# A change to a kernel

A Trainium2 kernel in raw Bass. Each change is traced through the code before it is run; then its result is given, and at the end why.

## The inputs

From the reference program:

~~~python
kernel_name = 'mk_cond_resid_d2_seqx_r8_0d1b16'
~~~

The reference program's inputs, by name, type and shape:

~~~text
x: float32 [8, 128, 512]
itok_Bx16_0_63: int32 [8, 16]
itok_B_207_1644: int32 [8]
itok_B_0_7: int32 [8]
L0_cond_Wq: float32 [4096, 512]
L0_cond_Wk: float32 [1024, 512]
L0_cond_Wv: float32 [1024, 512]
L0_cond_Wo: float32 [512, 4096]
L0_cond_q_norm_w: float32 [128]
L0_cond_k_norm_w: float32 [128]
L0_cond_k_cache: float32 [64, 32, 8, 128]
L0_cond_v_cache: float32 [64, 32, 8, 128]
L1_cond_W: float32 [512, 512]
L1_cond_Wr: float32 [8, 512]
L1_cond_A: float32 [8, 16, 512]
L1_cond_B: float32 [8, 512, 16]
~~~

## The kernel

This version passes the check below. Parts that the changes do not touch are left out, as marked.

~~~python
from contextlib import ExitStack
import numpy as np
import concourse.bass as bass
from concourse import mybir
F32 = mybir.dt.float32
F32R = mybir.dt.float32r
BF16 = mybir.dt.bfloat16
I32 = mybir.dt.int32
U32 = mybir.dt.uint32
ALU = mybir.AluOpType
ACT = mybir.ActivationFunctionType
AX_X = mybir.AxisListType.X
P = 128
B = 8
S = 128
HID = 512
D = 128
HALF = D // 2
HK = 8
REP = 4
PAGES, PSIZE, NPP = 64, 32, 16
L = PSIZE * NPP
KEYS = L + S
KT = KEYS // P
CT = L // P
KH = KEYS // 2
KC = HID // P
QW = REP * D
WW = QW + 2 * D
NH = REP + 1
G = HK * B
E, R = 8, 16
ER = E * R
WL = HID + ER + E
WLH = WL // 2
HB = B // 2
# ... lines 37 to 43 left out
C_IDENT = C_INVF + HALF
# ... lines 45 to 48 left out
I_BLOCK = 0
I_LEN = I_BLOCK + B * CT
I_LANG = I_LEN + B
I_END = I_LANG + B
TWO_PI = 2.0 * np.pi
# ... lines 54 to 62 stand in the diff
OP = REP * HID // B
MASK_AT = {0: [1], 1: [2], 2: [3, 4, 5], 3: [6, 7]}
W_AT = {2: [2], 3: [4], 4: [6]}
W_MID = {1: 0, 2: 1, 3: 3, 4: 5, 5: 7}
for n in range(B, HK * B):
    W_AT[n - 3] = [n]
WO_AT = {4: [0], 5: [1], 6: [3], 7: [5], 8: [7]}
WO_MID = {6: 2, 7: 4, 8: 6}
for n in range(B, (HK - 1) * B + 2):
    WO_AT[n + 1] = [n]
RING = 3
WARM = 20
TURN_X = {(B - 1, "QT"): 3, (B - 1, "KTC"): 4, (B - 1, "KTN"): 5}
SECOND = {(G - 2, "Q"): (0, 0), (G - 2, "KV"): (0, 1), (G - 1, "Q"): (1, 0), (G - 1, "KV"): (1, 1)}
def attention_lora(nc, xT, x, wqkv, wo, kv, normw, kpos, consts, ints, w1, wB, out):
    with ExitStack() as ctx:
        def sb(name, shape, dt=F32):
            return ctx.enter_context(nc.sbuf_tensor(name, shape, dt))
        def sem(name):
            return ctx.enter_context(nc.semaphore(name))
        xt_hi, xt_lo = sb("xt_hi", [P, 2, KC * S], F32R), sb("xt_lo", [P, 2, KC * S], F32R)
        w_raw = sb("w_raw", [P, RING, WP])
        w_hi, w_lo = sb("w_hi", [P, 2, KC * WW], F32R), sb("w_lo", [P, 2, KC * WW], F32R)
        wo_raw = sb("wo_raw", [P, RING, OP])
        wo_hi, wo_lo = sb("wo_hi", [P, 2, REP * HID], F32R), sb("wo_lo", [P, 2, REP * HID], F32R)
        xsplit = nc.dram_tensor("xsplit", (B, P, 2, KC * S), F32).ap()
        kv_raw = sb("kv_raw", [P, 2, CT, 2 * D])
        y = sb("y", [P, B, HID])
        mask = sb("mask", [P, B, KEYS], BF16)
# ... lines 92 to 99 left out
        rot = sb("rot", [P, NH, D])
        m2 = sb("m2", [P, NH, D])
        qt_hi, qt_lo = sb("qt_hi", [P, QW], F32R), sb("qt_lo", [P, QW], F32R)
        kt_hi, kt_lo = sb("kt_hi", [P, KEYS], F32R), sb("kt_lo", [P, KEYS], F32R)
        v_hi, v_lo = sb("v_hi", [P, KT, D], F32R), sb("v_lo", [P, KT, D], F32R)
        ps = sb("ps", [P, REP, KEYS])
        pt_hi, pt_lo = sb("pt_hi", [P, KT, REP, S], F32R), sb("pt_lo", [P, KT, REP, S], F32R)
        o_hi, o_lo = sb("o_hi", [P, REP * S], F32R), sb("o_lo", [P, REP * S], F32R)
        negmax = sb("negmax", [P, 2, REP])
        rowsum = sb("rowsum", [P, 2, REP])
        recip = sb("recip", [P, 2, REP])
# ... lines 111 to 119 left out
        blkf = sb("blkf", [P, B, CT])
        rows = sb("rows", [P, B, CT], I32)
# ... lines 122 to 132 left out
        ident = cst[:, C_IDENT:C_IDENT + P]
        def head_weights(h):
            return (w_hi[:, h % 2, :].rearrange("p (k n) -> p k n", k=KC),
                    w_lo[:, h % 2, :].rearrange("p (k n) -> p k n", k=KC))
        def split_cols(g):
            if 2 <= g < HB:
                return w_hi[:, 1, (g + 2) * KC * S:(g + 3) * KC * S], w_lo[:, 1, (g + 2) * KC * S:(g + 3) * KC * S]
            return xt_hi[:, g % 2, :], xt_lo[:, g % 2, :]
        def xt_tile(part, g, k):
            return split_cols(g)[part][:, k * S:(k + 1) * S]
        def final_x(b):
            if b < 2:
                return wo_hi[:, 0, (b + 1) * HID:(b + 2) * HID], wo_lo[:, 0, (b + 1) * HID:(b + 2) * HID]
            if b < 6:
                return w_hi[:, 1, b * KC * S:(b + 1) * KC * S], w_lo[:, 1, b * KC * S:(b + 1) * KC * S]
            return xt_hi[:, b % 2, :], xt_lo[:, b % 2, :]
# ... lines 149 to 152 left out
        def first_w(k):
            return (wr, u, rot, m2)[k][:].rearrange("p h d -> p (h d)")[:, 0:QW]
        first_kv = w_raw[:].rearrange("p r n -> p (r n)")[:, 0:KC * 2 * D].rearrange("p (k n) -> p k n", k=KC)
        first_wo = y[:, HB:B, :].rearrange("p b h -> p (b h)")
        ps_s = ctx.enter_context(nc.psum_tensor("ps_s", [P, 2, 2, 512], F32))
        ps_w = ctx.enter_context(nc.psum_tensor("ps_w", [P, NBANK, 512], F32))
# ... lines 159 to 161 left out
        s_w0 = [sem(f"first_wqkv{k}_landed") for k in range(KC)]
# ... lines 163 to 168 left out
        pe_q, pe_kv, pe_qt, pe_ktc, pe_ktn = sem("pe_q"), sem("pe_kv"), sem("pe_qt"), sem("pe_ktc"), sem("pe_ktn")
        pe_s, pe_t, pe_tn, pe_o, pe_y = sem("pe_s"), sem("pe_t"), sem("pe_tn"), sem("pe_o"), sem("pe_y")
        pe_xt, pe_ar, pe_half, pe_ht, pe_out = sem("pe_xt"), sem("pe_ar"), sem("pe_half"), sem("pe_ht"), sem("pe_out")
        a_xhi, a_whi, a_wohi = sem("a_xhi"), sem("a_whi"), sem("a_wohi")
        a_sincos, a_exp, a_q, a_kv, a_sq = sem("a_sincos"), sem("a_exp"), sem("a_q"), sem("a_kv"), sem("a_sq")
        a_qt, a_ktc, a_ktn, a_pt, a_norm, a_o = sem("a_qt"), sem("a_ktc"), sem("a_ktn"), sem("a_pt"), sem("a_norm"), sem("a_o")
        a_vhi, a_table, a_h, a_ge, a_ht = sem("a_vhi"), sem("a_table"), sem("a_h"), sem("a_ge"), sem("a_ht")
        d_tab, d_xlo, d_wlo, d_wolo, d_rows = sem("d_tab"), sem("d_xlo"), sem("d_wlo"), sem("d_wolo"), sem("d_rows")
        d_mask, d_bias, d_ang, d_ss, d_u, d_m2 = sem("d_mask"), sem("d_bias"), sem("d_ang"), sem("d_ss"), sem("d_u"), sem("d_m2")
        d_qt, d_ktc, d_ktn, d_max, d_pt = sem("d_qt"), sem("d_ktc"), sem("d_ktn"), sem("d_max"), sem("d_pt")
        d_recip, d_olo, d_y = sem("d_recip"), sem("d_olo"), sem("d_y")
# ... lines 180 to 184 left out
        def has(g):
            return 0 <= g < G
        def wait(eng, s, g, per=1, nth=None):
            count = g * per + (per if nth is None else nth)
            if g >= 0:
                eng.wait_ge(s, count)
# ... lines 191 to 220 stand in the diff
                    return
                if has(s + off):
                    wait(pe, freed, s + off, per, nth)
                    return
        def three_passes(out_ap, pairs, start=True, stop=True, before=None):
            n = len(pairs)
            last = None
            for k, (a_hi, a_lo, b_hi, b_lo) in enumerate(pairs):
                if before is not None:
# ... lines 230 to 232 left out
                last = nc.tensor.matmul(out_ap, a_lo, b_hi, start=False, stop=stop and k == n - 1)
            return last
        def final_turn_bank(c):
            return ps_s[:, 1, 0, :] if c < HB - 1 else ps_w[:, 2 + c % 2, :]
        def halves_bank(b, half):
            return bank("KV" if half else "Q") if b < 2 else ps_s[:, b % 2, half, :]
        def base_half(b, half):
            return (halves_bank(b, 1)[:, 0:HID - WLH], slice(WLH, HID)) if half else (halves_bank(b, 0)[:, 0:WLH], slice(0, WLH))
        def expert_bank(b):
            return halves_bank(b, 1)[:, HID - WLH:WLH]
        def result_bank(b):
            return (ps_w[:, 2, :], ps_w[:, 3, :], ps_w[:, 0, :], ps_s[:, 0, 1, :],
                    ps_w[:, 2, :], ps_w[:, 3, :], ps_s[:, 0, 0, :], ps_s[:, 1, 0, :])[b]
        kpos_stage = wo_raw[:].rearrange("p r n -> p (r n)")[:, 0:KEYS]
        def xt_stage(c):
            return by_chunk(y[:, c, :])
        def by_chunk(cols):
            return cols.rearrange("p (k s) -> p k s", k=KC)
# ... lines 251 to 253 left out
        def _(sp):
            def x_transposed(c):
                if c >= HB:
                    sp.wait_ge(d_wolo, c - HB + 1)
                cols = slice(c % HB * S, (c % HB + 1) * S)
                sp.dma_start(xt_stage(c), xT[c // HB].rearrange("p (k n) -> p k n", k=KC)[:, :, cols]
                             ).then_inc(s_xt[c % HB], 16)
            def keep_x(c):
                sp.wait_ge(a_xhi, c + 1)
                sp.wait_ge(d_xlo, c + 1)
# ... lines 264 to 272 left out
            def natural_x(half):
                sp.wait_ge(d_xlo, (half + 1) * HB)
                for j in range(HB):
                    sp.dma_start(y[:, half * HB + j, :], x[half * HB + j]).then_inc(s_y[j], 16)
# ... lines 277 to 281 left out
            def wo_load(n):
                if n == 0:
                    sp.wait_ge(d_mask, B)
                if n >= RING:
                    sp.wait_ge(d_wolo, REP + n - RING + 1)
# ... lines 287 to 290 left out
            w0 = wqkv[0].rearrange("p (k n) -> p k n", k=KC)
# ... lines 292 to 294 left out
            for c in range(2):
                k = slice(c * KC // 2, (c + 1) * KC // 2)
                sp.dma_start(first_kv[:, k, :], w0[:, k, QW:WW]).then_inc(s_w0kv[c], 16)
            for k in range(KC):
# ... lines 299 to 308 left out
            for s in range(G):
# ... lines 310 to 317 left out
                for n in W_AT.get(s + 1, ()):
# ... lines 319 to 321 left out
                elif s == 1:
# ... lines 323 to 332 left out
                for n in WO_AT.get(s + 1, ()):
# ... lines 334 to 341 left out
        def _(pool):
# ... lines 343 to 348 left out
            def gather_dma(g):
# ... lines 350 to 352 left out
                for t in range(CT):
# ... lines 354 to 364 left out
            def times_cosine(g):
                wait(pool, d_u, g)
                wait(pool, pe_ktn, g - 1)
                nc.gpsimd.tensor_tensor(rot[:].rearrange("p h (t d) -> p (h t) d", t=2),
# ... lines 369 to 371 left out
            def step(s):
                g1 = s + 1
                if has(g1):
                    inverse_norms(g1)
                    wait(pool, p_rstd, g1)
                    wait(pool, d_u, g1 - 1)
                    nc.gpsimd.tensor_tensor(wr[:], nw[:], rstd[:].unsqueeze(2).to_broadcast([P, NH, D]),
                                            ALU.mult).then_inc(p_wr, 1)
                    times_cosine(g1)
                    wait(pool, p_m1, g1 - 1)
                    wait(pool, d_m2, g1)
                    for a, c in ((0, HALF), (HALF, 0)):
                        nc.gpsimd.tensor_tensor(rot[:, :, a:a + HALF], rot[:, :, a:a + HALF],
                                                m2[:, :, c:c + HALF], ALU.add).then_inc(p_rot, 1)
                if has(s):
                    cached, new = kv_raw[:, s % 2, :, D:2 * D], raw[:, s % 2, QW + D:WW]
                    wait(pool, a_vhi, s, 2)
                    nc.gpsimd.tensor_tensor(v_lo[:, 0:CT, :], cached, v_hi[:, 0:CT, :].bitcast(F32), ALU.subtract).then_inc(p_v, 1)
                    nc.gpsimd.tensor_tensor(v_lo[:, CT, :], new, v_hi[:, CT, :].bitcast(F32), ALU.subtract).then_inc(p_v, 1)
# ... lines 391 to 406 left out
        def _(act):
            def split_x(c):
# ... lines 409 to 412 left out
                nc.scalar.activation(by_chunk(split_cols(c)[0]), xt_stage(c), ACT.Copy).then_inc(a_xhi, 1)
            def w_split(n):
                h = n // B + 1
                if n % B == 0:
                    wait(act, pe_q, B * (h - 1) - 1)
                elif n % B == 1:
                    wait(act, pe_kv, B * (h - 1) - 1)
                elif n == B - 3:
                    act.wait_ge(pe_kv, HB)
                    act.wait_ge(s_xkept[0], 64)
                    act.wait_ge(s_xkept[1], 64)
                act.wait_ge(s_wraw[n % RING], 16 * (n // RING + 1))
                c = w_piece(n)
                nc.scalar.activation(w_hi[:, h % 2, c], w_raw[:, n % RING, 0:c.stop - c.start], ACT.Copy).then_inc(a_whi, 1)
            def wo_split(n):
                h = n // B + 1
                if n % B == 0:
                    wait(act, pe_y, B * (h - 1) - 1)
                act.wait_ge(s_woraw[n % RING], 16 * (n // RING + 1))
                nc.scalar.activation(wo_hi[:, h % 2, wo_piece(n)], wo_raw[:, n % RING, :], ACT.Copy).then_inc(a_wohi, 1)
            def first_wo_split(h):
# ... lines 434 to 436 left out
                nc.scalar.activation(wo_hi[:, 0, c], first_wo[:, c], ACT.Copy).then_inc(a_wohi, 1)
            def expert_products(b):
# ... lines 439 to 444 left out
                elif b < B - 2:
                    act.wait_ge(d_base, 2 * b + 1)
                nc.scalar.activation(hflat[:, b * ER:(b + 1) * ER], expert_bank(b)[:, 0:ER], ACT.Copy).then_inc(a_h, 1)
# ... lines 448 to 451 left out
            def cosines():
                absang = ps[:, 1, 0:B * HALF].rearrange("p (b d) -> p b d", b=B)
                nc.scalar.activation(cos[:], absang, ACT.Sin, bias=halfpi[:, 0:1], scale=-1.0).then_inc(a_sincos, 1)
            def turn_x(s, unit):
# ... lines 456 to 462 stand in the diff
                    act.wait_ge(pe_y, G - B)
                elif c == 2:
                    act.wait_ge(pe_kv, G)
                nc.scalar.activation(final_x(c)[0], final_turn_bank(c), ACT.Copy).then_inc(a_xhi, 1)
            def queries(g):
                wait(act, pe_q, g)
                wait(act, d_u, g - 2)
                nc.scalar.activation(raw[:, g % 2, 0:QW], query_bank(g), ACT.Copy).then_inc(a_q, 1)
            def keys_values(g):
                wait(act, pe_kv, g)
                wait(act, p_v, g - 2, 2)
                nc.scalar.activation(raw[:, g % 2, QW:WW], keys_values_bank(g)[:, 0:2 * D], ACT.Copy).then_inc(a_kv, 1)
            def squares(g):
                wait(act, a_kv, g)
                wait(act, a_q, g)
# ... lines 478 to 480 left out
                    act.wait_ge(d_wlo, SPLITS)
                elif g == 1:
                    act.wait_ge(d_cos, 1)
                nc.scalar.activation((wr if g == 0 else u)[:].rearrange("p h d -> p (h d)"), raw[:, g % 2, 0:QW + D],
# ... lines 485 to 497 stand in the diff
                    wait(act, d_max, s, 4, h + 1)
                    nc.scalar.activation(ps[:, h, :], ps[:, h, :], ACT.Exp, bias=negmax[:, s % 2, h:h + 1], scale=-1.0,
                                         accum_out=rowsum[:, s % 2, h:h + 1]).then_inc(a_exp, 1)
                def norm(h):
                    wait(act, d_recip, s, 4, h + 1)
                    nc.scalar.activation(ps[:, h, :], ps[:, h, :], ACT.Copy, scale=recip[:, s % 2, h:h + 1]).then_inc(a_norm, 1)
                def probs(h):
                    wait(act, pe_t, s, 4, h + 1)
# ... lines 506 to 512 stand in the diff
                elif s == 1:
                    first_wo_split(2)
                if has(s):
                    exps(0)
# ... lines 517 to 523 left out
                if has(g2):
                    queries(g2)
# ... lines 526 to 529 left out
                        split_x(s + 3)
                    exps(2)
                    norm(2)
                if has(s - 1):
                    wait(act, pe_o, s - 1)
# ... lines 535 to 548 stand in the diff
                        wo_split(WO_MID[s])
                    exps(3)
# ... lines 551 to 573 stand in the diff
                    expert_products(s - (G - 2))
            act.wait_ge(p_init, 2)
            nc.scalar.activation(unused[:], mhalf[:, 0:1], ACT.Sin).then_inc(a_table, 1)
            wh = head_weights(0)[0]
            def first_kv_high(c):
                act.wait_ge(s_w0kv[c], 16)
                k = slice(c * KC // 2, (c + 1) * KC // 2)
                nc.scalar.activation(wh[:, k, QW:WW], first_kv[:, k, :], ACT.Copy).then_inc(a_whi, 1)
# ... lines 582 to 584 left out
            for k in range(KC):
                act.wait_ge(s_w0[k], 16)
                nc.scalar.activation(wh[:, k, 0:QW], first_w(k), ACT.Copy).then_inc(a_whi, 1)
            keys_values(0)
# ... lines 589 to 596 left out
            keys_values(1)
            act.wait_ge(d_rot, 2)
            wait(act, p_rstd, 0)
            for h in range(2):
                nc.scalar.activation(rot[:, h, :], rot[:, h, :], ACT.Copy, scale=rstd[:, h:h + 1]).then_inc(a_scaled, 1)
            cached_keys(0)
            turned_queries(0)
# ... lines 604 to 611 left out
            def gated(c):
                act.wait_ge(pe_ht, c + 1)
                nc.scalar.activation(pt_hi[:, c, :, :].rearrange("p h q -> p (h q)"), ps_w[:, c, :], ACT.Copy).then_inc(a_ht, 1)
# ... lines 615 to 626 left out
        def _(dve):
            def low(out_ap, full, hi):
                return nc.vector.tensor_tensor(out_ap, full, hi.bitcast(F32), ALU.subtract)
            def w_split(n):
                dve.wait_ge(a_whi, SPLITS + n + 1)
                h, c = n // B + 1, w_piece(n)
                low(w_lo[:, h % 2, c], w_raw[:, n % RING, 0:c.stop - c.start], w_hi[:, h % 2, c]).then_inc(d_wlo, 1)
            def wo_split(n):
                dve.wait_ge(a_wohi, REP + n + 1)
                h, c = n // B + 1, wo_piece(n)
                low(wo_lo[:, h % 2, c], wo_raw[:, n % RING, :], wo_hi[:, h % 2, c]).then_inc(d_wolo, 1)
            def first_wo_split(h):
                dve.wait_ge(a_wohi, h + 1)
                c = slice(h * HID, (h + 1) * HID)
                low(wo_lo[:, 0, c], first_wo[:, c], wo_hi[:, 0, c]).then_inc(d_wolo, 1)
            def split_x(c):
                dve.wait_ge(a_xhi, c + 1)
                low(by_chunk(split_cols(c)[1]), xt_stage(c), by_chunk(split_cols(c)[0])).then_inc(d_xlo, 1)
# ... lines 645 to 656 left out
            def add_half(b, half):
                if half == 0 and b < 2:
                    dve.wait_ge(pe_half, b + 1)
                product, cols = base_half(b, half)
                nc.vector.tensor_tensor(y[:, b, cols], product, y[:, b, cols], ALU.add).then_inc(d_base, 1)
            def add_base(b):
                for half in (1, 0):
                    add_half(b, half)
            def final_turn(c):
                dve.wait_ge(a_xhi, B + c + 1)
                low(final_x(c)[1], final_turn_bank(c), final_x(c)[0]).then_inc(d_xlo, 1)
            def turn_x(s, unit):
# ... lines 669 to 675 stand in the diff
                nc.vector.tensor_reduce(sumsq[:], (wr if g == 0 else u)[:], AX_X, ALU.add).then_inc(d_ss, 1)
            def times_sine(g):
                wait(dve, d_u, g)
                if g == 0:
                    dve.wait_ge(d_tab, 1)
                elif g == 1:
                    dve.wait_ge(d_rot, 2)
                wait(dve, p_rot, g - 2, 2)
                nc.vector.tensor_tensor(m2[:], u[:], sin[:, g % B, :].unsqueeze(1).to_broadcast([P, NH, D]),
# ... lines 685 to 697 stand in the diff
                    return keys.rearrange("p (c k) -> p c k", c=2)
                def rowmax(h):
                    if s < B and h == 0:
                        dve.wait_ge(d_mask, s + 1)
                    wait(dve, pe_s, s, 4, h + 1)
                    wait(dve, pe_tn, s - 1)
                    nc.vector.tensor_tensor_reduce(out=halves(ps[:, h, :]), in0=ps_s[:, h % 2, :, 0:KH], in1=halves(mask[:, b, :]),
                                                   scale=-SCALE, scalar=3.0e38, op0=ALU.add, op1=ALU.min,
                                                   accum_out=negmax[:, s % 2, h:h + 1]).then_inc(d_max, 1)
# ... lines 707 to 710 left out
                def probs(h):
                    wait(dve, a_pt, s, 5, h + 1)
                    low(pt_lo[:, 0:CT, h, :], bank(f"T{h}").rearrange("p (t q) -> p t q", t=CT),
                        pt_hi[:, 0:CT, h, :]).then_inc(d_pt, 1)
                if has(s):
                    rowmax(0)
                if has(g1) and s > 0:
                    sums_of_squares(g1)
# ... lines 719 to 721 left out
                if has(s) and not (has(g1) and s > 0):
# ... lines 723 to 725 left out
                for n in W_AT.get(s - 1, ()):
                    w_split(n)
                for n in WO_AT.get(s - 1, ()):
                    wo_split(n)
# ... lines 730 to 742 left out
                if has(g1):
                    wait(dve, p_wr, g1 - 1)
                    wait(dve, d_ss, g1)
                    nc.vector.tensor_tensor(u[:].rearrange("p h d -> p (h d)"), raw[:, g1 % 2, 0:QW + D],
# ... lines 747 to 751 left out
                if has(g1):
                    times_sine(g1)
                if has(s - 1):
                    wait(dve, a_o, s - 1)
                    low(o_lo[:], bank("O"), o_hi[:]).then_inc(d_olo, 1)
# ... lines 757 to 764 left out
                    biased(4)
                    add_base(4)
                    largest(4)
                if has(s):
                    rowmax(3)
# ... lines 770 to 775 stand in the diff
                if 0 < s <= B:
                    dve.wait_ge(s_y[(s - 1) % HB], 16 * ((s - 1) // HB + 1))
                if has(s - 1):
                    wait(dve, pe_y, s - 1)
                    yb = y[:, (s - 1) % B, :]
                    nc.vector.tensor_tensor(yb, bank("Y"), yb, ALU.add).then_inc(d_y, 1)
                if HB <= s + 3 < B:
# ... lines 783 to 800 stand in the diff
                if G - 2 <= s < G:
                    biased(s - (G - 2))
                    add_half(s - (G - 2), 1)
                for unit in ("QT", "KTC", "KTN"):
                    turn_x(s, unit)
                if has(s):
                    probs(3)
                    wait(dve, a_pt, s, 5)
                    low(pt_lo[:, CT, :, :].rearrange("p h q -> p (h q)"), bank("TN"),
                        pt_hi[:, CT, :, :].rearrange("p h q -> p (h q)")).then_inc(d_pt, 1)
                if s == B:
                    biases()
            n_tab = [0]
            def tab(ins):
                ins.then_inc(d_gate, 1)
                n_tab[0] += 1
                dve.wait_ge(d_gate, n_tab[0])
            ang = ps[:, 0, 0:B * HALF].rearrange("p (b d) -> p b d", b=B)
# ... lines 819 to 822 left out
            def first_w_low(k):
                dve.wait_ge(a_whi, 2 + k + 1)
                low(wl[:, k, 0:QW], first_w(k), wh[:, k, 0:QW]).then_inc(d_wlo, 1)
            def first_kv_low(c):
                dve.wait_ge(a_whi, c + 1)
                k = slice(c * KC // 2, (c + 1) * KC // 2)
                low(wl[:, k, QW:WW], first_kv[:, k, :], wh[:, k, QW:WW]).then_inc(d_wlo, 1)
# ... lines 830 to 833 left out
            def gates(c):
                half = slice(c * HB, (c + 1) * HB)
                batches = range(c * HB, (c + 1) * HB)
                def first_index(n, values):
# ... lines 838 to 841 left out
                    tab(nc.vector.tensor_copy(topf[:, n, half].unsqueeze(2), topi[:, n, half, 0:1]))
                    tab(nc.vector.tensor_tensor(gate[:, n, half, :], cst[:, C_EXPERT:C_ROW].unsqueeze(1).to_broadcast([P, HB, E]),
                                                topf[:, n, half].unsqueeze(2).to_broadcast([P, HB, E]), ALU.is_equal))
                dve.wait_ge(d_gate, n_tab[0])
                nc.vector.tensor_tensor(gd[:, half].unsqueeze(2), top[:, half, 1:2], top[:, half, 0:1], ALU.subtract).then_inc(d_gd, 1)
                first_index(0, logits)
                tab(nc.vector.scalar_tensor_tensor(out=others[:, half, :], in0=gate[:, 0, half, :], scalar=MASKED, in1=logits[:, half, :],
# ... lines 849 to 851 left out
                tab(nc.vector.tensor_scalar(gs[:, half], ge[:, half], 1.0, None, ALU.add))
                tab(nc.vector.reciprocal(gd[:, half], gs[:, half]))
                tab(nc.vector.tensor_scalar(gw[:, 0, half], gd[:, half], LORA_SCALING, None, ALU.mult))
                tab(nc.vector.tensor_tensor(gw[:, 1, half], gw[:, 0, half], ge[:, half], ALU.mult))
                for n in range(2):
                    tab(nc.vector.tensor_tensor(gate[:, n, half, :], gate[:, n, half, :],
                                                gw[:, n, half].unsqueeze(2).to_broadcast([P, HB, E]), ALU.mult))
                tab(nc.vector.tensor_tensor(gate[:, 0, half, :], gate[:, 0, half, :], gate[:, 1, half, :], ALU.add))
                dve.wait_ge(a_h, (c + 1) * HB)
                hh = hflat[:, c * HB * ER:(c + 1) * HB * ER].rearrange("p (e r) -> p e r", r=R)
                nc.vector.tensor_tensor(hh, hh, gate[:, 0, half, :].rearrange("p b e -> p (b e)").unsqueeze(2).to_broadcast([P, HB * E, R]),
# ... lines 863 to 892 left out
            wait(dve, a_kv, 0)
            wait(dve, a_q, 0)
# ... lines 895 to 902 left out
            nc.vector.tensor_tensor(rot[:].rearrange("p h (t d) -> p (h t) d", t=2), u[:].rearrange("p h (t d) -> p (h t) d", t=2),
# ... lines 904 to 906 left out
            for a, c in ((0, HALF), (HALF, 0)):
                nc.vector.tensor_tensor(rot[:, :, a:a + HALF], rot[:, :, a:a + HALF], m2[:, :, c:c + HALF], ALU.add).then_inc(d_rot, 1)
            dve.wait_ge(d_rot, 2)
            wait(dve, p_rstd, 0)
            for h in range(NH - 1, 1, -1):
                nc.vector.tensor_scalar(rot[:, h, :], rot[:, h, :], rstd[:, h:h + 1], None, ALU.mult).then_inc(d_scaled, 1)
            cached_keys(0)
            turned_queries(0)
# ... lines 915 to 921 left out
            def gated(c):
                dve.wait_ge(a_ht, c + 1)
                low(pt_lo[:, c, :, :].rearrange("p h q -> p (h q)"), ps_w[:, c, :],
                    pt_hi[:, c, :, :].rearrange("p h q -> p (h q)")).then_inc(d_ht, 1)
# ... lines 926 to 942 left out
        @block.tensor
        def _(pe):
            def turn_x(s, unit):
                c = turned(s, unit)
# ... lines 947 to 955 stand in the diff
            def x_tiles(b, c0, c1):
                x_hi, x_lo = final_x(b)
                return [(x_hi[:, k * S:(k + 1) * S], x_lo[:, k * S:(k + 1) * S], w1h[:, k, c0:c1], w1l[:, k, c0:c1])
                        for k in range(KC)]
            def final_turn(c, ready):
                wait(pe, d_y, G - B + c)
                pe.wait_ge(*ready)
                for k in range(KC):
                    last = nc.tensor.transpose(final_turn_bank(c)[:, k * S:(k + 1) * S], y[:, c, k * P:(k + 1) * P], ident)
                last.then_inc(pe_xt, 1)
            def half_layer(s, unit):
                if (s, unit) not in SECOND:
                    return
                b, half = SECOND[s, unit]
                pe.wait_ge(d_wlo, SPLITS + HK * B)
                pe.wait_ge(d_xlo, B + b + 1)
                wait_bank(pe, s, unit)
# ... lines 973 to 979 stand in the diff
                    pe.wait_ge(a_h, b - 1)
                    pe.wait_ge(d_base, 2 * (b - 1))
            def second_layer(b):
                free_second_layer(b)
                for k, (a_hi, a_lo, b_hi, b_lo) in enumerate(x_tiles(b, 0, WL)):
                    for n, (a, w) in enumerate(((a_hi, b_hi), (a_hi, b_lo), (a_lo, b_hi))):
                        for half in range(2):
                            last = nc.tensor.matmul(halves_bank(b, half)[:, 0:WLH], a, w[:, half * WLH:(half + 1) * WLH],
                                                    start=k == 0 and n == 0, stop=k == KC - 1 and n == 2)
                last.then_inc(pe_ar, 1)
            def experts_alone(b):
                free_second_layer(b)
                three_passes(expert_bank(b), x_tiles(b, HID, WL)).then_inc(pe_ar, 1)
            def project_queries(g):
                if g < B:
                    pe.wait_ge(d_xlo, g + 1)
                else:
                    pe.wait_ge(s_xback[g % 2], 32 * ((g - B) // 2 + 1))
                    if g % B == 0:
                        pe.wait_ge(d_wlo, SPLITS + g)
                if g >= 2:
                    wait_bank(pe, g - 2, "Q")
                def weights_split(k):
                    if g == 0:
                        pe.wait_ge(d_wlo, 2 + k + 1)
                wh, wl = head_weights(g // B)
# ... lines 1006 to 1026 stand in the diff
            def turn_queries(g):
# ... lines 1028 to 1039 stand in the diff
                wait_bank(pe, g - 1, "KTC")
                for t in range(CT):
                    last = nc.tensor.transpose(bank("KTC")[:, t * P:(t + 1) * P], kv_raw[:, g % 2, t, 0:D], ident)
                last.then_inc(pe_ktc, 1)
            def step(s):
                g1, g2 = s + 1, s + 2
                def scores(h):
                    if h == 0:
                        wait(pe, d_qt, s)
                        wait(pe, d_ktc, s)
                        wait(pe, d_ktn, s)
                    if 4 * s + h >= 2:
                        pe.wait_ge(d_max, 4 * s + h - 1)
                    qh, ql = qt_hi[:, h * S:(h + 1) * S], qt_lo[:, h * S:(h + 1) * S]
                    for n, (a, c) in enumerate(((qh, kt_hi), (qh, kt_lo), (ql, kt_hi))):
                        for half in range(2):
                            last = nc.tensor.matmul(ps_s[:, h % 2, half, 0:KH], a, c[:, half * KH:(half + 1) * KH],
                                                    start=n == 0, stop=n == 2)
# ... lines 1058 to 1063 stand in the diff
                    last.then_inc(pe_t, 1)
                if has(s):
                    scores(0)
                    scores(1)
                if s == G:
                    second_layer(2)
                if has(g2):
                    project_queries(g2)
                half_layer(s, "Q")
                if has(s):
                    scores(2)
                if has(s) and s >= G - HB + 1:
                    final_turn(s - (G - HB + 1), (d_max, 4 * s + 2))
                if has(s - 1):
                    wait(pe, d_pt, s - 1, 5)
                    wait(pe, p_v, s - 1, 2)
                    wait_bank(pe, s, "O")
                    three_passes(bank("O"), [(v_hi[:, t, :], v_lo[:, t, :],
                                              pt_hi[:, t, :, :].rearrange("p h q -> p (h q)"),
                                              pt_lo[:, t, :, :].rearrange("p h q -> p (h q)")) for t in range(KT)]
                                 ).then_inc(pe_o, 1)
                if s == G:
# ... lines 1086 to 1100 stand in the diff
                    side = (s - 1) // B % 2
                    def output_weights_split(h):
                        if s == 1:
                            pe.wait_ge(d_wolo, h + 1)
                        elif (s - 1) % B == 0 and h == 0:
                            pe.wait_ge(d_wolo, REP + s - 1)
# ... lines 1107 to 1131 stand in the diff
            pe.wait_ge(d_xlo, 1)
            project_keys_values(0)
            project_queries(0)
            project_queries(1)
            project_keys_values(1)
            turn_cached_keys(0)
            turn_queries(0)
            turn_new_keys(0)
            for s in range(G + 1):
                step(s)
            def turn_gated(c):
                pe.wait_ge(d_hg, c + 1)
                for j in range(HB):
                    b = c * HB + j
                    last = nc.tensor.transpose(ps_w[:, c, j * S:(j + 1) * S], hflat[:, b * ER:(b + 1) * ER], ident)
                last.then_inc(pe_ht, 1)
            def lora(b):
# ... lines 1149 to 1151 left out
                if b == 0:
                    pe.wait_ge(d_wolo, REP + (HK - 1) * B + 2)
# ... lines 1154 to 1157 left out
                three_passes(result_bank(b), [(pt_hi[:, c, j, :], pt_lo[:, c, j, :], wo_hi[:, 0, 0:HID], wo_lo[:, 0, 0:HID])],
                             start=b < B - 2).then_inc(pe_out, 1)
            second_layer(5)
            pe.wait_ge(d_y, G)
            turn_gated(0)
            final_turn(B - 1, (d_pt, 5 * G))
# ... lines 1164 to 1169 left out
            three_passes(result_bank(B - 1), last_base[0:KC // 2], stop=False)
            turn_gated(1)
            three_passes(result_bank(B - 1), last_base[KC // 2:KC], start=False, stop=False)
            for b in range(HB, B):
                lora(b)
def kernel(**inputs):
# ... lines 1176 to 1179 left out
    def tiles(m):
        return m.reshape(KC, P, -1).transpose(1, 0, 2).reshape(P, -1)
    x = a["x"]
    xT = x.transpose(2, 0, 1).reshape(KC, P, 2, B * S // 2).transpose(2, 1, 0, 3).reshape(2, P, -1)
# ... lines 1184 to 1186 left out
    wo = a["L0_cond_Wo"].T.reshape(HK, REP, D, HID).transpose(0, 2, 1, 3).reshape(HK, P, -1)
    kv = np.concatenate([a["L0_cond_k_cache"], a["L0_cond_v_cache"]], -1).transpose(2, 0, 1, 3).reshape(HK * PAGES * PSIZE, 2 * D)
    normw = np.broadcast_to(np.concatenate([a["L0_cond_q_norm_w"]] * REP + [a["L0_cond_k_norm_w"]]), (P, NH * D))
# ... lines 1190 to 1197 left out
    kpos = np.empty((P, KEYS), np.float32)
    kpos[:, 0:L] = np.arange(L)
    kpos[:, L:KEYS] = -2.0**32
    ints = np.empty((P, I_END), np.int32)
    pages = a["itok_Bx16_0_63"].reshape(B, CT, P // PSIZE)[:, :, rows // PSIZE]
    ints[:, I_BLOCK:I_LEN] = pages.transpose(2, 0, 1).reshape(P, B * CT)
# ... lines 1204 to 1210 left out
    out = nc.dram_tensor("out", (B, S, HID), F32, kind="ExternalOutput").ap()
# ... lines 1212 to 1214 left out
~~~

## The check

Each version is built for the chip and then run in the instruction-level simulator with its race detector on. The run must end, and the outputs must be finite and agree with the reference within bounds. A version can fail by a data race, a semaphore race, a deadlock, NaN or inf, wrong values, a read of memory that it has not written, or a refusal by the build. The simulator fills memory that was never written with NaN and refuses most reads of bytes that still belong to an earlier tile.

## Change 1, to the kernel above

~~~diff
--- before.py
+++ after.py
@@ -54,9 +54,8 @@
 TWO_PI_A = round(TWO_PI * 2**12) / 2**12
 TWO_PI_B = float(np.float32(TWO_PI - TWO_PI_A))
 PI_BELOW = 3.1415925
-UNITS = ["Q", "O", "T0", "T1", "Y", "T2", "QT", "KTC", "KV", "KTN", "T3", "TN"]
-NU = len(UNITS)
-NBANK = 4
+BANKS = (("Q", "T0", "QT", "KV"), ("O", "Y", "TN"), ("T1", "KTC"), ("T2", "T3"))
+NBANK = len(BANKS)
 SPLITS = KC + 2
 WP = KC * WW // B
 WP1 = KC * WL // B
@@ -191,30 +190,37 @@
         def wait_kv(eng, g):
             eng.wait_ge(s_kv[g % 2], 64 * (g // 2 + 1))
         def bank(unit):
-            return ps_w[:, UNITS.index(unit) % NBANK, :]
+            return ps_w[:, [unit in users for users in BANKS].index(True), :]
+        def new_keys_bank():
+            return ps_s[:, 1, 1, 512 - S:512]
+        def queries_turned_bank(g):
+            return bank("O") if g == 0 else bank("QT")
+        def x_turned_bank(unit):
+            return ps_s[:, 1, 1, :] if unit == "KTN" else bank(unit)
         def query_bank(g):
-            return bank("T0") if g == 1 else bank("Q")
+            return bank("T2") if g == 1 else bank("Q")
         def keys_values_bank(g):
-            return bank("O") if g == 0 else bank("KV")
+            return bank("O") if g in (0, 2) else bank("KV")
         FREES = {"O": (d_olo, 1, 1, -1), "T0": (d_pt, 5, 1, 0), "Q": (a_q, 1, 1, 2), "T1": (d_pt, 5, 2, 0),
-                 "QT": (d_qt, 1, 1, 1), "KTC": (d_ktc, 1, 1, 1), "KTN": (d_ktn, 1, 1, 1), "Y": (d_y, 1, 1, -1),
+                 "QT": (d_qt, 1, 1, 1), "KTC": (d_ktc, 1, 1, 1), "Y": (d_y, 1, 1, -1),
                  "T2": (d_pt, 5, 3, 0), "KV": (a_kv, 1, 1, 2), "T3": (d_pt, 5, 4, 0), "TN": (d_pt, 5, 5, 0)}
         def turned(s, unit):
             return TURN_X.get((s - (G - B), unit))
         def wait_bank(pe, s, unit):
-            n = UNITS.index(unit)
+            users = [users for users in BANKS if unit in users][0]
+            n = users.index(unit)
             while True:
-                n -= NBANK
+                n -= 1
                 if n < 0:
-                    n, s = n + NU, s - 1
+                    n, s = n + len(users), s - 1
                 if s < -2:
                     return
-                freed, per, nth, off = FREES[UNITS[n]]
-                if turned(s, UNITS[n]) is not None:
-                    pe.wait_ge(d_xlo, B + turned(s, UNITS[n]) + 1)
+                freed, per, nth, off = FREES[users[n]]
+                if turned(s, users[n]) is not None:
+                    pe.wait_ge(d_xlo, B + turned(s, users[n]) + 1)
                     return
-                if (s, UNITS[n]) in SECOND:
-                    b, half = SECOND[s, UNITS[n]]
+                if (s, users[n]) in SECOND:
+                    b, half = SECOND[s, users[n]]
                     pe.wait_ge(d_base, 2 * b + half + 1)
                     if half:
                         pe.wait_ge(a_h, b + 1)
@@ -456,7 +462,7 @@
                 c = turned(s, unit)
                 if c is not None:
                     act.wait_ge(pe_xt, c + 1)
-                    nc.scalar.activation(final_x(c)[0], bank(unit), ACT.Copy).then_inc(a_xhi, 1)
+                    nc.scalar.activation(final_x(c)[0], x_turned_bank(unit), ACT.Copy).then_inc(a_xhi, 1)
             def final_turn(c):
                 act.wait_ge(pe_xt, c + 1)
                 if c == 0:
@@ -485,13 +491,13 @@
                                      ACT.Square).then_inc(a_sq, 1)
             def turned_queries(g):
                 wait(act, pe_qt, g)
-                nc.scalar.activation(qt_hi[:], bank("QT"), ACT.Copy).then_inc(a_qt, 1)
+                nc.scalar.activation(qt_hi[:], queries_turned_bank(g), ACT.Copy).then_inc(a_qt, 1)
             def cached_keys(g):
                 wait(act, pe_ktc, g)
                 nc.scalar.activation(kt_hi[:, 0:L], bank("KTC"), ACT.Copy).then_inc(a_ktc, 1)
             def new_keys(g):
                 wait(act, pe_ktn, g)
-                nc.scalar.activation(kt_hi[:, L:KEYS], bank("KTN")[:, 0:S], ACT.Copy).then_inc(a_ktn, 1)
+                nc.scalar.activation(kt_hi[:, L:KEYS], new_keys_bank(), ACT.Copy).then_inc(a_ktn, 1)
             def step(s):
                 g1, g2 = s + 1, s + 2
                 def exps(h):
@@ -506,7 +512,8 @@
                     nc.scalar.activation(pt_hi[:, 0:CT, h, :], bank(f"T{h}").rearrange("p (t q) -> p t q", t=CT),
                                          ACT.Copy).then_inc(a_pt, 1)
                 if has(g1) and s > 0:
-                    keys_values(g1)
+                    if s > 1:
+                        keys_values(g1)
                     squares(g1)
                 if s == 0:
                     split_x(3)
@@ -535,14 +542,14 @@
                     wait(act, pe_y, s - 2)
                     nc.scalar.activation(o_hi[:], bank("O"), ACT.Copy).then_inc(a_o, 1)
                 if has(s):
-                    probs(0)
                     wait_kv(act, s)
                     wait(act, a_kv, s)
                     wait(act, pe_o, s - 1)
                     nc.scalar.activation(v_hi[:, 0:CT, :], kv_raw[:, s % 2, :, D:2 * D], ACT.Copy).then_inc(a_vhi, 1)
                     nc.scalar.activation(v_hi[:, CT, :], raw[:, s % 2, QW + D:WW], ACT.Copy).then_inc(a_vhi, 1)
-                if has(s):
+                    probs(0)
                     probs(1)
+                    probs(2)
                     if s in W_MID:
                         w_split(W_MID[s])
                     if s in WO_MID:
@@ -551,23 +558,22 @@
                     norm(3)
                 if s == 0:
                     first_wo_split(0)
-                if has(s):
-                    probs(2)
+                for n in W_AT.get(s, ()):
+                    w_split(n)
                 if has(g1):
                     turned_queries(g1)
                     cached_keys(g1)
-                for n in W_AT.get(s, ()):
-                    w_split(n)
-                if has(g1):
                     new_keys(g1)
-                for n in WO_AT.get(s, ()):
-                    wo_split(n)
-                for unit in ("QT", "KTC", "KV", "KTN"):
+                if s == 0:
+                    keys_values(g2)
+                for unit in ("QT", "KTC", "KTN"):
                     turn_x(s, unit)
                 if has(s):
                     probs(3)
                     wait(act, pe_tn, s)
                     nc.scalar.activation(pt_hi[:, CT, :, :].rearrange("p h q -> p (h q)"), bank("TN"), ACT.Copy).then_inc(a_pt, 1)
+                for n in WO_AT.get(s, ()):
+                    wo_split(n)
                 if s == 0:
                     first_wo_split(1)
                 if G - 2 <= s < G:
@@ -669,7 +675,7 @@
                 c = turned(s, unit)
                 if c is not None:
                     dve.wait_ge(a_xhi, B + c + 1)
-                    low(final_x(c)[1], bank(unit), final_x(c)[0]).then_inc(d_xlo, 1)
+                    low(final_x(c)[1], x_turned_bank(unit), final_x(c)[0]).then_inc(d_xlo, 1)
             def sums_of_squares(g):
                 wait(dve, a_sq, g)
                 wait(dve, p_rstd, g - 1)
@@ -685,13 +691,13 @@
                                         ALU.mult).then_inc(d_m2, 1)
             def turned_queries(g):
                 wait(dve, a_qt, g)
-                low(qt_lo[:], bank("QT"), qt_hi[:]).then_inc(d_qt, 1)
+                low(qt_lo[:], queries_turned_bank(g), qt_hi[:]).then_inc(d_qt, 1)
             def cached_keys(g):
                 wait(dve, a_ktc, g)
                 low(kt_lo[:, 0:L], bank("KTC"), kt_hi[:, 0:L]).then_inc(d_ktc, 1)
             def new_keys(g):
                 wait(dve, a_ktn, g)
-                low(kt_lo[:, L:KEYS], bank("KTN")[:, 0:S], kt_hi[:, L:KEYS]).then_inc(d_ktn, 1)
+                low(kt_lo[:, L:KEYS], new_keys_bank(), kt_hi[:, L:KEYS]).then_inc(d_ktn, 1)
             def step(s):
                 g1, b = s + 1, s % B
                 def halves(keys):
@@ -770,6 +776,7 @@
                     probs(0)
                 if has(s):
                     probs(1)
+                    probs(2)
                     over_sum(3)
                 for c in MASK_AT.get(s, ()):
                     masks(c, c + 1)
@@ -783,18 +790,14 @@
                     split_x(s + 3)
                 if s == 0:
                     split_x(3)
-                if has(s):
-                    probs(2)
-                if has(g1):
-                    turned_queries(g1)
-                    cached_keys(g1)
-                if s == 0:
                     first_wo_split(0)
                 if s in W_MID:
                     w_split(W_MID[s])
                 if s in WO_MID:
                     wo_split(WO_MID[s])
                 if has(g1):
+                    turned_queries(g1)
+                    cached_keys(g1)
                     new_keys(g1)
                 if s == G - 2:
                     dve.wait_ge(d_bias, B)
@@ -947,9 +950,12 @@
                 if c is None:
                     return
                 wait(pe, d_y, G - B + c)
-                wait_bank(pe, s, unit)
+                if unit == "KTN":
+                    wait(pe, d_max, s, 4)
+                else:
+                    wait_bank(pe, s, unit)
                 for k in range(KC):
-                    last = nc.tensor.transpose(bank(unit)[:, k * S:(k + 1) * S], y[:, c, k * P:(k + 1) * P], ident)
+                    last = nc.tensor.transpose(x_turned_bank(unit)[:, k * S:(k + 1) * S], y[:, c, k * P:(k + 1) * P], ident)
                 last.then_inc(pe_xt, 1)
             w1h = w_hi[:, 0, 0:KC * WL].rearrange("p (k n) -> p k n", k=KC)
             w1l = w_lo[:, 0, 0:KC * WL].rearrange("p (k n) -> p k n", k=KC)
@@ -973,7 +979,7 @@
                 three_passes(halves_bank(b, half)[:, 0:WLH], x_tiles(b, half * WLH, (half + 1) * WLH)
                              ).then_inc(pe_ar if half else pe_half, 1)
             def free_second_layer(b):
-                pe.wait_ge(d_xlo, B + b + 1)
+                pe.wait_ge(d_xlo, B + (6 if b == HB - 1 else b + 1))
                 if b < HB:
                     pe.wait_ge(d_max, 4 * G - 1 + b % 2)
                 else:
@@ -1006,21 +1012,15 @@
                 three_passes(query_bank(g), [(xt_tile(0, g, k), xt_tile(1, g, k), wh[:, k, 0:QW], wl[:, k, 0:QW])
                                          for k in range(KC)], before=weights_split).then_inc(pe_q, 1)
             def turn_new_keys(g):
-                if g == 0:
-                    wait(pe, a_kv, 0)
-                else:
-                    wait_bank(pe, g - 1, "KTN")
-                nc.tensor.transpose(bank("KTN")[:, 0:S], rot[:, REP, :], ident).then_inc(pe_ktn, 1)
-            def project_keys_values(g, new_keys_of=None):
+                nc.tensor.transpose(new_keys_bank(), rot[:, REP, :], ident).then_inc(pe_ktn, 1)
+            def project_keys_values(g):
                 if g == 1:
                     wait(pe, a_q, 0)
-                elif g >= 2:
+                elif g > 2:
                     wait_bank(pe, g - 2, "KV")
                 def between(k):
                     if g == 0:
                         pe.wait_ge(d_wlo, k // 2 + 1)
-                    if new_keys_of is not None and k == KC - 1:
-                        turn_new_keys(new_keys_of)
                 wh, wl = head_weights(g // B)
                 three_passes(keys_values_bank(g)[:, 0:2 * D], [(xt_tile(0, g, k), xt_tile(1, g, k), wh[:, k, QW:WW], wl[:, k, QW:WW])
                                                       for k in range(KC)], before=between).then_inc(pe_kv, 1)
@@ -1028,12 +1028,11 @@
                 if g == 0:
                     pe.wait_ge(a_scaled, 2)
                     pe.wait_ge(d_scaled, NH - 2)
-                    wait(pe, a_q, 1)
                 else:
                     wait(pe, p_rot, g - 1, 2)
                     wait_bank(pe, g - 1, "QT")
                 for h in range(REP):
-                    last = nc.tensor.transpose(bank("QT")[:, h * S:(h + 1) * S], rot[:, h, :], ident)
+                    last = nc.tensor.transpose(queries_turned_bank(g)[:, h * S:(h + 1) * S], rot[:, h, :], ident)
                 last.then_inc(pe_qt, 1)
             def turn_cached_keys(g):
                 wait_kv(pe, g)
@@ -1058,6 +1057,8 @@
                     last.then_inc(pe_s, 1)
                 def turn_probs(h):
                     wait(pe, a_norm, s, 4, h + 1)
+                    if s == 0 and h == 2:
+                        wait(pe, a_q, 1)
                     wait_bank(pe, s, f"T{h}")
                     for t in range(CT):
                         last = nc.tensor.transpose(bank(f"T{h}")[:, t * S:(t + 1) * S], ps[:, h, t * P:(t + 1) * P], ident)
@@ -1086,15 +1087,16 @@
                     second_layer(3)
                     final_turn(B - 2, (d_pt, 5 * G))
                     second_layer(4)
-                if has(s):
-                    turn_probs(0)
                 if has(s) and s >= G - HB + 1:
                     pe.wait_ge(d_xlo, B + s - (G - HB + 1) + 1)
                 if has(s):
                     scores(3)
+                    turn_probs(0)
                     turn_probs(1)
                 if s == 0:
                     project_keys_values(g2)
+                if has(s):
+                    turn_probs(2)
                 if has(s - 1):
                     wait(pe, d_olo, s - 1)
                     wait_bank(pe, s, "Y")
@@ -1107,25 +1109,23 @@
                     three_passes(bank("Y"), [(o_hi[:, h * S:(h + 1) * S], o_lo[:, h * S:(h + 1) * S],
                                               wo_hi[:, side, h * HID:(h + 1) * HID], wo_lo[:, side, h * HID:(h + 1) * HID])
                                              for h in range(REP)], before=output_weights_split).then_inc(pe_y, 1)
-                if has(s):
-                    turn_probs(2)
                 if has(g1):
                     turn_queries(g1)
                     turn_cached_keys(g1)
-                turn_x(s, "QT")
-                turn_x(s, "KTC")
-                half_layer(s, "KV")
-                if has(g2) and s > 0:
-                    project_keys_values(g2, new_keys_of=g1)
-                elif has(g1):
                     turn_new_keys(g1)
-                turn_x(s, "KTN")
+                for unit in ("QT", "KTC", "KTN"):
+                    turn_x(s, unit)
                 if has(s):
                     turn_probs(3)
+                    if s == 0:
+                        wait(pe, a_kv, g2)
                     wait_bank(pe, s, "TN")
                     for h in range(REP):
                         last = nc.tensor.transpose(bank("TN")[:, h * S:(h + 1) * S], ps[:, h, L:KEYS], ident)
                     last.then_inc(pe_tn, 1)
+                half_layer(s, "KV")
+                if has(g2) and s > 0:
+                    project_keys_values(g2)
             pe.wait_ge(s_cst, 16)
             for _ in range(WARM):
                 nc.tensor.transpose(ps_s[:, 0, 0, 0:P], ident, ident)
~~~

### Trace

1. Hunks in order.
- Units/NU are replaced by BANKS: bank 0 = Q,T0,QT,KV; bank 1 = O,Y,TN; bank 2 = T1,KTC; bank 3 = T2,T3. KTN leaves ps_w.
- Helpers: `new_keys_bank` = ps_s[:,1,1,384:512]; `queries_turned_bank(0)` = O; `x_turned_bank("KTN")` = ps_s[:,1,1,:]; `query_bank(1)` = T2; `keys_values_bank(2)` = O. `wait_bank` walks BANKS.
- ACT: turn_x, turned_queries and new_keys operands change; `keys_values(2)` moves into step 0; probs(0..2) and the weight splits move.
- DVE: the same operands; probs(2) moves up, turned_queries and cached_keys move down.
- PE turn_x: KTN waits on d_max, with the new operand.
- free_second_layer(3) waits for d_xlo B+6.
- turn_new_keys loses its waits; project_keys_values(2) loses wait_bank; turn_queries(0) loses the a_q wait; turn_probs(2) of s=0 gains it.
- PE step: scores(3) before turn_probs(0); turn_probs(2) before Y; turn_new_keys follows turn_cached_keys; `half_layer(s,"KV")` and the KV projection go to the end of the step, after TN.

2. New-keys region. Scores write columns 0:KH with KH = 320, and new keys take 384:512: disjoint bytes, one bank. Can `rowmax(3)` on VectorE read the bank while the transpose writes it? turn_queries(s+1) runs first and waits through `wait_bank(pe, s, "QT")` on T0, which is d_pt ≥ 5s+1. DVE issues rowmax(3) before probs(0), and the Trainium skill states VectorE is a strict FIFO with a DRAIN between ops; turn_cached_keys also waits d_pt ≥ 5s+2. Next writer of the bank is scores(1) of s+1, after scores(0) has waited d_ktn. Closed by those waits.

3. Start-up. KV(0) uses bank 1, and turn_queries(0) uses it next after `pe.wait_ge(a_scaled, 2)`, which ACT posts after keys_values(0). KV(2) uses bank 1 at s=0, after scores(0) has waited d_qt ≥ 1. Q(1) sits in bank 3, and T2 of s=0 is the first to overwrite it, behind `wait(pe, a_q, 1)`. KV(1) sits in bank 0, and Q(2) waits a_kv ≥ 2 by walking back to KV of s=-1. TN of s=0 waits a_kv ≥ 3 before reusing bank 1, and ACT issues keys_values(2) before its wait on pe_tn. No cycle and no open read there.

4. Middle trip, s=10. Bank 0: Q(12) waits a_kv ≥ 12 (KV of s=9, g=11). ACT's keys_values(11) opens step 10, and the projection was issued at the end of PE step 9. T0 waits a_q ≥ 13, QT waits d_pt ≥ 51, KV waits d_qt ≥ 12. Bank 1: O waits TN(9), d_pt ≥ 50; Y waits d_olo ≥ 10; TN waits d_y ≥ 10. Bank 2: T1 waits d_ktc ≥ 11, KTC waits d_pt ≥ 52. Bank 3: T2 waits d_pt ≥ 49, T3 waits d_pt ≥ 53. DVE issues probs(0), probs(1), probs(2), then y, then turned_queries, cached_keys, new_keys, then probs(3). PE meets its waits in a compatible order, so a middle trip runs.

5. Step G-2 = 62. half_layer "Q" is (0,0); T0 then waits d_base ≥ 1. The call of `add_half(0, 0)` is in lines left out. The text from `rowmax(3)` through y's addition is printed without it, and in the passing code Y followed Q in bank 0 and waited on the same d_base before pe_y, so the call lies before probs(0). half_layer "KV" (0,1) then waits on QT at s=62: FREES gives offset 1, so d_qt ≥ 64, posted by `turned_queries(63)`. DVE issues that before `biased(0)`. No cycle at 62.

6. Step G-1 = 63. Here `TURN_X` gives QT → 3, KTC → 4, KTN → 5, since 63-(64-8) = 7 = B-1. PE order: turn_x QT, KTC, KTN, turn_probs(3), TN, then `half_layer(s, "KV")`. SECOND gives (1,1). It calls `wait_bank(pe, 63, "KV")`: index 3 in bank 0, previous user index 2 = "QT". `turned(63, "QT")` is 3, so the line `pe.wait_ge(d_xlo, B + turned(s, users[n]) + 1)` asks for d_xlo ≥ 8+3+1 = 12.

7. Who brings d_xlo to 12? The eight split_x give 8. Final turns 0, 1, 2 at s = 61, 62, 63 give 11; `scores(3)` at s=63 is behind d_xlo ≥ 11. The twelfth is DVE's `turn_x(63, "QT")`. final_turn(6) and (7) are turned only after step 63 on PE, so they cannot supply it.

8. DVE order at s=63 is `biased(s - (G - 2))`, `add_half(s - (G - 2), 1)`, and only afterwards `for unit in ("QT", "KTC", "KTN"): turn_x(s, unit)`. add_half(1,1) reads `halves_bank(1, 1)[:, 0:HID - WLH]`, the product of half_layer(63,"KV"). add_half itself waits only for half 0. The body of biased is among the lines left out, so the exact wait cannot be quoted. Yet the product's own increment is pe_ar (`pe_ar if half else pe_half`), and the version that passes must hold DVE for it before add_half(1,1). DVE therefore stands before turn_x until half_layer(63,"KV") completes.

9. Could that product already be complete? It is written once for b=1, by the half_layer call that PE has not passed. PE waits for d_xlo = 12; DVE posts it only after the product. In the old order KV's predecessor in bank 0 was Y, freed by d_y, which DVE posts before biased. Merging QT and KV into one bank adds the edge, while DVE's order of add_half and turn_x is not altered. The cycle closes: PE half_layer → d_xlo 12 → DVE turn_x QT → DVE add_half(1,1) → pe_ar 2 → PE half_layer.

10. Does ACT break it? ACT's turn_x(63,"QT") waits pe_xt ≥ 4 and posts a_xhi, but d_xlo is incremented by DVE alone. ACT's expert_products(1) stands at the end of its step and also needs the product. Nothing breaks the cycle.

11. Remaining places. turn_x "KTN" waits d_max ≥ 256, so rowmax(3) has left ps_s[:,1,1]. second_layer(3) overwrites ps_s[:,1] after d_xlo ≥ 14, covering the KTN turn. final_turn(6) on ps_w bank 2 waits d_pt ≥ 320, later on DVE than the KTC turn. These close; the last two lie past the stuck point.

12. Weighing: start-up, middle trips and step 62 close under printed waits. At step 63 the cycle of steps 6 to 9 holds on every schedule, though the form of DVE's wait for its own operand is unseen. The forecast is a deadlock between TensorE and VectorE in the last full step.

Verdict before the run: it deadlocks (chance of passing: 4 in 100).

### Result

The version deadlocked.

~~~text
DeadlockException: Deadlock detected!
simulate(): machine quiescent with 41 timeline(s) still parked — deadlock:
  core 0 I-10264: parked on SemWait { wait: SyncWait { sync_type: semaphore, id: 143, ant_name: Some("pe_ar"), wait_mode: sem_ge_imm, wait_value: Some(2), wait_reg: None }, receive_overhead_ns: 7 }
  core 0 I-18966: parked on SemWait { wait: SyncWait { sync_type: semaphore, id: 167, ant_name: Some("d_xlo"), wait_mode: sem_ge_imm, wait_value: Some(12), wait_reg: None }, receive_overhead_ns: 29 }
[cut]
~~~

## Trying a fix

Steps 6 to 9 of the trace found it: `d_xlo` 12 is TensorE's wait in `wait_bank(pe, 63, "KV")`, and `pe_ar` 2 is the missing second expert-half product, awaited (likely inside `biased(1)`) before VectorE's `turn_x(63, "QT")`. VectorE must turn x first; both bank waits stay intact.

~~~diff
--- before.py
+++ after.py
@@ -802,9 +802,9 @@
                 if s == G - 2:
                     dve.wait_ge(d_bias, B)
+                for unit in ("QT", "KTC", "KTN"):
+                    turn_x(s, unit)
                 if G - 2 <= s < G:
                     biased(s - (G - 2))
                     add_half(s - (G - 2), 1)
-                for unit in ("QT", "KTC", "KTN"):
-                    turn_x(s, unit)
                 if has(s):
                     probs(3)
~~~

VectorE's three turns at s=63 need only `a_xhi`, which ACT posts from `pe_xt` before its expert products. TensorE turns them before the KV half, so `d_xlo` reaches 14 and that half can start. No count changes, and step 62 has no turns. `probs(3)` still follows `add_half`, but the KV half does not await it. The remaining risk is a race or a tail-order fault in lines left out that the deadlock hid. Chance of passing: 86 in 100.

The patched version passed the check.

The run confirms that turning x first on VectorE clears the deadlock; the patched version was not run on a chip. It cures the fault without a new wait and keeps the change's banks. It also puts the `KTC` and `KTN` turns ahead of `biased(1)` and `add_half(1, 1)`, although TensorE's wait for `d_xlo` 12 asks only for the `QT` turn. "VectorE must turn x first" is too strong: KV behind a unit freed before `biased` could also break the cycle. The place of the `pe_ar` wait was guessed from left-out lines.

## Why change 1 failed

A bank's next writer may wait only for a release that the consumer engine can post without that writer's own product. This comes from the code: TensorE and VectorE each run an in-order stream, and neither can pass its wait, so a chip would hang too. Before change 1 VectorE had the same order, but KV followed Y in its bank, and `d_y` freed Y before `biased`.

The trace in hindsight. The forecast was right. Steps 6 to 9 decided it and hold. Step 8 rested on the left-out body of `biased`; the parked wait on `pe_ar` settles that the product is awaited, though the message does not name the engine. The patched version moved only VectorE's turns and passed, which bears out the edge that step 9 names and shows no second fault behind it. Step 5 inferred the place of `add_half(0, 0)` from left-out lines; no result names that place.

To carry over. When PSUM units are regrouped into banks, work out each unit's new predecessor in the special last steps, and check that the consumer engine posts the predecessor's release before it waits for the unit's own product.
